# A change to a kernel

A Trainium2 kernel in raw Bass. Each change is traced through the code before it is run; then its result is given, and at the end why.

## The inputs

From the reference program:

~~~python
kernel_name = 'mk_sandwich_d1_jaxref_r8_ff4c01'
_drawn_inputs = setup_inputs
def setup_inputs(seed: int=0):
    np.random.seed(seed)
    _w = jnp.asarray
    def _L0_attn_setup():
        import jax, jax.numpy as jnp
        import numpy as np
        B, S, EMB = (2, 256, 512)
        NHEADS, KVHEADS, HEAD_D = (32, 8, 128)
        SPLITS = (NHEADS * HEAD_D, KVHEADS * HEAD_D, KVHEADS * HEAD_D)
        key = jax.random.key(seed)
        k1, k2, k3 = jax.random.split(key, 3)
        q = jax.random.normal(k1, (B, S, EMB), dtype=jnp.float32)
        w_qkv = jax.random.normal(k2, (sum(SPLITS), EMB), dtype=jnp.float32) * 0.02
        w_dense = jax.random.normal(k3, (EMB, NHEADS * HEAD_D), dtype=jnp.float32) * 0.02
        return {'q': q, 'w_qkv': w_qkv, 'w_dense': w_dense}
    _L0_attn_in = _L0_attn_setup()
    def _L0_ffn_setup():
        import jax, jax.numpy as jnp
        import numpy as np
        BS = 128
        FP8_MAX = 448.0
        def act_quant(x):
            T, K = x.shape
            xb = x.reshape(T, K // BS, BS)
            amax = jnp.max(jnp.abs(xb), axis=-1)
            scale = amax / FP8_MAX + 1e-12
            xq = (xb / scale[:, :, None]).reshape(T, K)
            return (xq, scale)
        def linear_dsv3(x, wq, w_scale):
            T, K = x.shape
            N = wq.shape[0]
            xq, xs = act_quant(x)
            xdq = (xq.reshape(T, K // BS, BS) * xs[:, :, None]).reshape(T, K)
            wdq = (wq.reshape(N // BS, BS, K // BS, BS) * w_scale[:, None, :, None]).reshape(N, K)
            return xdq @ wdq.T
        key = jax.random.key(seed)
        ks = jax.random.split(key, 4)
        DIM, INTER = (512, 1792)
        def make_qweight(k, n, m):
            w = jax.random.normal(k, (n, m), dtype=jnp.float32) * 0.02
            wb = w.reshape(n // BS, BS, m // BS, BS)
            amax = jnp.max(jnp.abs(wb), axis=(1, 3))
            scale = amax / FP8_MAX + 1e-12
            wq = (wb / scale[:, None, :, None]).reshape(n, m)
            return (wq, scale)
        x = jax.random.normal(ks[0], (2, 128, DIM), dtype=jnp.float32)
        w1, w1_scale = make_qweight(ks[1], INTER, DIM)
        w3, w3_scale = make_qweight(ks[2], INTER, DIM)
        w2, w2_scale = make_qweight(ks[3], DIM, INTER)
        return {'x': x, 'w1': w1, 'w1_scale': w1_scale, 'w3': w3, 'w3_scale': w3_scale, 'w2': w2, 'w2_scale': w2_scale}
    _L0_ffn_in = _L0_ffn_setup()
    _d = {'L0_attn_q': _L0_attn_in['q'], 'L0_attn_w_qkv': _L0_attn_in['w_qkv'], 'L0_attn_w_dense': _L0_attn_in['w_dense'], 'L0_ffn_w1': _L0_ffn_in['w1'], 'L0_ffn_w1_scale': _L0_ffn_in['w1_scale'], 'L0_ffn_w3': _L0_ffn_in['w3'], 'L0_ffn_w3_scale': _L0_ffn_in['w3_scale'], 'L0_ffn_w2': _L0_ffn_in['w2'], 'L0_ffn_w2_scale': _L0_ffn_in['w2_scale']}
    _x0 = _d['L0_attn_q']
    _d['L0_attn_q'] = jax.random.normal(jax.random.fold_in(jax.random.key(seed), 1), (1, 1024, 512), dtype=_x0.dtype)
    del _x0
    return _d
def setup_inputs(seed=0):
    import zlib
    import numpy as np
    out = dict(_drawn_inputs(seed))
    spreads = {}
    factors = {}
    for name, (base, spread) in spreads.items():
        noise = np.random.default_rng([zlib.crc32(name.encode()), seed]).standard_normal(out[name].shape)
        drawn = base * np.exp(spread * noise) if base else spread * noise
        out[name] = jnp.asarray(drawn.astype(out[name].dtype))
    for name, factor in factors.items():
        out[name] = (out[name] * factor).astype(out[name].dtype)
    return out
~~~

## The kernel

This version passes the check below. Parts that the changes do not touch are left out, as marked.

~~~python
from contextlib import ExitStack
import concourse.bass as bass
from concourse import mybir
F32 = mybir.dt.float32
F32R = mybir.dt.float32r
ALU = mybir.AluOpType
ACT = mybir.ActivationFunctionType
AXX = mybir.AxisListType.X
P = 128
BANK = 512
KB = 1024
NEG = -1.0e38
# ... lines 13 to 15 left out
def sandwich_kernel(nc, x, w_v, w_qk, w_dense, w_up, w_down, s_up, s_down, out):
    S, D = x.shape
    G, HG = w_dense.shape[0], w_dense.shape[2]
    KT = D // P
    NT = S // P
    C = w_up.shape[0]
    CW = w_up.shape[3] // 2
    CB = CW // P
    SCALE = float(P) ** -0.5
    TPB = BANK // P
    T = G * NT
# ... lines 27 to 31 left out
    LAST = ORDER[:NT - 2] + [ORDER[NT - 1], ORDER[NT - 2]]
    TILES = ORDER * (G - 1) + LAST
# ... lines 34 to 41 left out
        return ("q", 2 * r * HG + head), ("q", (2 * r + 1) * HG + head)
    VALUES = ([(i, 0) for i in range(NT)] + [(i, 1) for i in range(NT // 2, NT)] + [(i, 1) for i in range(NT // 2)])
# ... lines 44 to 49 stand in the diff
    POOL_LOW = {4: (), 5: (), 6: (), 7: (3,)}
    def swaps(t):
# ... lines 52 to 63 left out
    def step_items(t):
        s, g, items, following, two = t % NT, t // NT, [], t < T - 1, p_banks(t) == 2
        last = g == G - 1
# ... lines 67 to 110 left out
        elif s in (4, 6):
# ... lines 112 to 117 left out
    def pair_items(t):
        g, s, last = t // NT, t % NT, TILES[t]
# ... lines 120 to 138 left out
        items += [("Y", t + 1, 0), far[0], ("E", t + 3, 3), last_turns[0], ("Y", t + 1, 1), far[1], last_turns[1],
                  ("Y", t + 1, 2), far[2], last_turns[2], ("Y", t + 1, 3), far[3], last_turns[3], ("A", t + 1)]
        return [item for item in items if item]
    ATTENTION = [item for t in range(2) for item in step_items(t)]
    for t in SWAPPED:
# ... lines 144 to 152 stand in the diff
                ("PV", 2, 0): 3.8, ("S", 2, 0): -23.5, ("S", 2, 1): -20, ("S", 2, 2): -27.1, ("S", 2, 3): -12.1,
                ("Y", 2, 0): 7.8, ("Y", 2, 1): 1.4, ("P", 3, 0, 0): -28.1, ("P", 3, 1, 0): -2.3, ("PV", 3, 1): 5.9,
                ("PV", 3, 3): -8.3, ("PV", 3, 4): -2.3, ("PV", 3, 6): -4.8, ("S", 3, 0): -11.4, ("S", 3, 2): -9.6,
                ("S", 3, 3): -10.6, ("Y", 3, 0): 16.7, ("Y", 3, 1): 11.1, ("P", 4, 0, 0): 12.2, ("P", 4, 0, 1): -39,
                ("P", 4, 0, 2): -5.5, ("PV", 4, 0): 5.7, ("PV", 4, 1): 9.3, ("S", 4, 0): -20.8, ("S", 4, 1): -17.3,
                ("S", 4, 2): -21, ("Y", 4, 3): -4.4, ("Y", 5, 0): 3.2, ("Y", 5, 2): 4.6, ("Y", 5, 3): 2.3,
# ... lines 159 to 198 left out
    def in_order(moves):
# ... lines 200 to 206 left out
        return [*ATTENTION[:first], *(waiting[pairs[k][0]].pop() for k in sorted(range(len(pairs)), key=place)),
# ... lines 208 to 211 left out
    SOFT = {item: k for k, item in enumerate([(0, u) for u in range(HG)] + [item[1:] for item in ATTENTION if item[0] == "S"])}
    assert list(SOFT)[HG:] == [item[1:] for item in ATTENTION if item[0] == "E"]
    LAST_SCORE = [max(SOFT[t, u] for u in range(HG)) for t in range(T)]
    ACT_NORMS = {("P", 59, 1, 3): [("square_y", 0), ("norm_y", 0)], ("P", 60, 0, 0): [("square_x1", 0), ("square_y", 1)],
                 ("E", 61, 2): [("square_y", 2)], ("E", 62, 2): [("norm_y", 1)],
                 ("P", 61, 1, 1): [("square_y", 3), ("norm_y", 2)], ("P", 61, 1, 3): [("square_x1", 1)],
                 ("P", 62, 0, 1): [("square_y", 4)], ("P", 62, 1, 0): [("square_x1", 2)],
                 ("P", 62, 1, 1): [("norm_y", 3)], ("P", 62, 1, 3): [("norm_x1", 0)], ("P", 63, 0, 0): [("norm_x1", 1)],
# ... lines 220 to 227 stand in the diff
                 ("E", 62, 0): [("offset_x1", 0), ("offset_y", 2)], ("E", 62, 1): [("sum_y", 3)],
                 ("A", 60): [("sum_y", 4), ("offset_x1", 1)], ("P", 62, 0, 0): [("offset_y", 3)],
                 ("E", 63, 0): [("offset_y", 4)], ("A", 61): [("scales", 0)], ("P", 63, 0, 0): [("sum_y", 5)],
# ... lines 231 to 237 stand in the diff
                  ("E", 59, 0): [("up_0", 3)], ("E", 59, 3): [("up_0", 4), ("up_0", 5)], ("E", 60, 2): [("root_y", 0)],
# ... lines 239 to 255 left out
    with ExitStack() as ctx:
        base = -(-nc.sbuf_base // 64) * 64
        def at(name, kb, shape, dt=F32):
            return nc.alloc_sbuf_tensor_at(name, shape, dt, offset=base + int(kb * KB))
        def sem(name):
            return ctx.enter_context(nc.semaphore(name))
        PARTS = ("hi", "lo")
# ... lines 263 to 285 left out
        oT = [at(f"oT_{p}", 72 + 2 * n, [P, BANK], F32R) for n, p in enumerate(PARTS)]
        kT = [[at(f"kT{e}_{p}", (198, 76)[e] + 4 * n, [P, S], F32R) for n, p in enumerate(PARTS)] for e in range(2)]
        y = at("y", 84, [P, NT, D])
        qT = [[at(f"qT{e}_{p}", 150 + 4 * e + 2 * n, [P, HG * P], F32R) for n, p in enumerate(PARTS)] for e in range(3)]
        q_raw = [at(f"q_raw{e}", 178 + 2 * e, [P, HG * P]) for e in range(2)]
        raw_wd = at("raw_wd", 134, [P, HG, D])
# ... lines 292 to 298 stand in the diff
        x1 = at("x1", 198, [P, NT, D])
        spare = [214 * KB]
        def small(name, shape):
            count = 1
            for n in shape[1:]:
# ... lines 304 to 309 left out
        ident = small("ident", [P, P])
# ... lines 311 to 319 left out
        amax, qs, qr = (small(n, [P, 2, KT]) for n in ("amax", "qs", "qr"))
        hmax, hs, hr = (small(n, [P, 2, CB]) for n in ("hmax", "hs", "hr"))
        g_sb = mask[:, 0:2 * CW].rearrange("p (s c) -> p s c", s=2)
        h_sb = mask[:, 2 * CW:4 * CW].rearrange("p (s c) -> p s c", s=2)
# ... lines 324 to 329 stand in the diff
        psOY = ctx.enter_context(nc.psum_tensor("psOY", [P, 2, BANK], F32))
        psO, psY = psOY[:, 0, :], psOY[:, 1, :]
        quad_bank = [psT[:, 0, :], psT[:, 1, :], psO, psY]
        x_in = [sem(f"x_in{i}") for i in range(NT)]
        scales_in = sem("scales_in")
        wv0_in = [sem(f"wv0_in{k}") for k in range(KT)]
        wv1_in = sem("wv1_in")
        raw_in = [sem(f"raw_in{e}") for e in range(2)]
        v_out = [sem(f"v_out{e}") for e in range(3)]
        outA, outB = sem("outA"), sem("outB")
        kv_in = [sem(f"kv_in{e}") for e in range(2)]
        q_in = [sem(f"q_in{e}") for e in range(2)]
        swap_out, swap_in = [sem(f"swap_out{u}") for u in range(HG)], [sem(f"swap_in{u}") for u in range(HG)]
        swap_turned, swap_hi, swap_lo, swap_hi_pool, swap_lo_pool = (sem(n) for n in ("swap_turned", "swap_hi", "swap_lo",
                                                                                      "swap_hi_pool", "swap_lo_pool"))
        wd_in, ffn_in, out_done, ffn_free = sem("wd_in"), sem("ffn_in"), sem("out_done"), sem("ffn_free")
        const_ready = sem("const_ready")
        pool_passed, dve_passed, pool_step, ffn_step = (sem(n) for n in ("pool_passed", "dve_passed", "pool_step",
                                                                         "ffn_step"))
        wv_hi, wv_lo_pool, wv_lo_dve = sem("wv_hi"), sem("wv_lo_pool"), sem("wv_lo_dve")
        stat_x, rstd_x, offset_x, xn_ready = (sem(n) for n in ("stat_x", "rstd_x", "offset_x", "xn_ready"))
        x_full, x_hi, x_lo, x32_ready = (sem(n) for n in ("x_full", "x_hi", "x_lo", "x32_ready"))
        vu_full, vu_done = sem("vu_full"), sem("vu_done")
        tsum_ready, tf_hi, tf_lo = sem("tsum_ready"), sem("tf_hi"), sem("tf_lo")
        ssum_ready, wa_hi, wa_lo, ws_hi, ws_lo = (sem(n) for n in ("ssum_ready", "wa_hi", "wa_lo", "ws_hi", "ws_lo"))
        p_full, w_done, a_done = sem("p_full"), sem("w_done"), sem("a_done")
        q_hi, q_lo, kv_hi, kv_lo = (sem(n) for n in ("q_hi", "q_lo", "kv_hi", "kv_lo"))
        wd_ready = sem("wd_ready")
        stat_fin, rstd_fin = sem("stat_fin"), sem("rstd_fin")
        mean_y, var_y, rstd_y, off_y, yn_ready = (sem(n) for n in ("mean_y", "var_y", "rstd_y", "off_y", "yn_ready"))
        mean_x, x1_ready, var_x1, rstd_x1, off_x1, x1n_ready = (sem(n) for n in ("mean_x", "x1_ready", "var_x1", "rstd_x1",
                                                                                "off_x1", "x1n_ready"))
        own_step, xn1_ready = sem("own_step"), sem("xn1_ready")
        t_full, t_hi, t_done = sem("t_full"), sem("t_hi"), sem("t_done")
        s_full, s_done, e_done, r_done, p_ready = (sem(n) for n in ("s_full", "s_done", "e_done", "r_done", "p_ready"))
        o_full, o_hi, o_done, y_full, y_done = (sem(n) for n in ("o_full", "o_hi", "o_done", "y_full", "y_done"))
        scaled, up_ready, down_ready = sem("scaled"), sem("up_ready"), sem("down_ready")
# ... lines 367 to 372 stand in the diff
            return t[:, :, i * P:(i + 1) * P]
        def x_rows(t, i):
            first = 2 * B11 if i < NT // 2 else 2 * T4
            return t[:, first:first + KT, i % TPB * P:(i % TPB + 1) * P]
# ... lines 377 to 406 left out
        def _(sp):
# ... lines 408 to 480 left out
            for t in range(2, T):
# ... lines 482 to 491 left out
                if n == 4 and g + 1 < G:
                    if g >= 1:
                        sp.wait_ge(o_full, g * NT)
# ... lines 495 to 497 left out
                if t == T - NT + 2:
# ... lines 499 to 501 left out
                if t == T - NT + 3:
# ... lines 503 to 512 stand in the diff
                else:
# ... lines 514 to 517 left out
        def _(pool):
# ... lines 519 to 524 left out
            def values_weight(f, k):
                pool.wait_ge(wv_hi, f * KT + k + 1)
# ... lines 527 to 566 left out
            def norm_head(t, h):
# ... lines 568 to 571 left out
                nc.gpsimd.tensor_scalar(row, row, rsum[:, column(t, h)], 1.0, ALU.mult, ALU.mult).then_inc(p_ready, 1)
# ... lines 573 to 578 left out
            def prepare(c, slot, k):
# ... lines 580 to 586 left out
                scales = table[:, bass.ds(col, n)].unsqueeze(2).broadcast_to([P, n, P])
                step = c * (2 * PIECES) + 2 * k
                nc.gpsimd.tensor_tensor(blocks, blocks, scales, ALU.mult).then_inc(ffn_step, 1)
                pool.wait_ge(ffn_step, step + 1)
                wait_apart()
                nc.gpsimd.tensor_scalar(hi, source, 1.0, 1.0, ALU.mult, ALU.mult).then_inc(ffn_step, 1)
                pool.wait_ge(ffn_step, step + 2)
                low(lo, source, hi).then_inc(done, 1)
                if k == PIECES - 1:
# ... lines 596 to 609 stand in the diff
            def residual(n):
                i = LAST[n]
# ... lines 612 to 614 left out
            def norms(kind, n):
# ... lines 616 to 621 left out
                elif kind == "up_0":
                    if n == 0:
                        pool.wait_ge(o_full, T - NT - 1)
# ... lines 625 to 629 left out
                elif kind == "up_1":
                    if n == 0:
                        pool.wait_ge(ffn_in, 64)
                        pool.wait_ge(o_full, T)
# ... lines 634 to 640 stand in the diff
                            pool.wait_ge(gu_full, c * NT)
                        if i == KT:
# ... lines 643 to 650 stand in the diff
                if s >= 1:
                    i = LAST[s - 1]
                    pool.wait_ge(z_ready, s)
                    nc.gpsimd.tensor_tensor(x1[:, i, :], x1[:, i, :], y[:, i, :], ALU.add).then_inc(fin_ready, 1)
            nc.gpsimd.memset(half[:], -0.5).then_inc(const_ready, 1)
            nc.gpsimd.memset(ident[:], 0.0).then_inc(const_ready, 1)
# ... lines 657 to 695 left out
            for u in range(HG - 1):
                nc.gpsimd.memset(probs_short[:, u, BANK - SPAN * (HG - 1 - u):BANK], 0.0).then_inc(const_ready, 1)
# ... lines 698 to 700 left out
            for u in range(HG - 1):
                nc.gpsimd.memset(probs_long[:, u, S - SPAN * (HG - 1 - u):S], 0.0).then_inc(const_ready, 1)
            for item in with_norms(in_order(POOL_MOVES), POOL_NORMS):
# ... lines 704 to 711 left out
                    lo_of_swap(*args)
                elif kind == "D":
# ... lines 714 to 720 stand in the diff
                        nc.gpsimd.memset(masks[u][:], 0.0).then_inc(const_ready, 1)
                        pool.wait_ge(const_ready, MASKS + 3 * u + 1)
                        nc.gpsimd.memset(end[:, u + 1:HG, :], NEG).then_inc(const_ready, 1)
                        nc.gpsimd.tensor_scalar(end[:, u, :], mask[:, S - SPAN:S], 1.0, 1.0, ALU.mult,
                                                ALU.mult).then_inc(const_ready, 1)
                elif kind == "zeros":
                    pool.wait_ge(swap_lo, low_count(T, False))
                    if low_count(T, True):
                        pool.wait_ge(swap_lo_pool, low_count(T, True))
                    for u in range(HG - 1):
                        nc.gpsimd.memset(probs_mid[:, u, mid - SPAN * (HG - 1 - u):mid], 0.0).then_inc(const_ready, 1)
                elif kind in NORM_KINDS:
                    norms(*item)
            with pool.Fori(0, (C - 3) // 2) as r:
                for e in range(2):
# ... lines 736 to 742 stand in the diff
            def normalise_x(i):
                act.wait_ge(offset_x, i + 1)
                nc.scalar.activation(xt[:, i, :], xt[:, i, :], ACT.Identity, bias=nmean[:, i:i + 1],
                                     scale=rstd[:, i:i + 1]).then_inc(xn_ready, 1)
            def values_weight(f, k):
# ... lines 748 to 751 left out
                nc.scalar.copy(wv[0][:, k, f * BANK:(f + 1) * BANK], raw[f][:, k, :]).then_inc(wv_hi, 1)
            def hi_of_x(i):
                act.wait_ge(x_full, i + 1)
                bank = psS[:, i % 4 // 2, i % 2 * BANK:(i % 2 + 1) * BANK]
                nc.scalar.copy(x_rows(xf[0], i), bank.rearrange("p (k c) -> p k c", c=P)).then_inc(x_hi, 1)
            def take_values(u):
# ... lines 758 to 760 left out
                nc.scalar.copy(vout[:, u % 3, :], quad_bank[u % 4]).then_inc(vu_done, 1)
# ... lines 762 to 821 left out
            def hi_of_xn1(i):
                act.wait_ge(t_full, T_ATT + i + 1)
                nc.scalar.copy(tile_of(xn1T[0], LAST[i]),
                               psT[:, i % 2, :].rearrange("p (a b) -> p a b", b=P)).then_inc(t_hi, 1)
# ... lines 826 to 834 stand in the diff
            act.wait_ge(const_ready, 1)
            nc.scalar.copy(half[:, 1:2], half[:, 0:1])
# ... lines 837 to 885 left out
            for item in with_norms(in_order(ACT_MOVES), ACT_NORMS):
# ... lines 887 to 897 left out
                elif kind == "O":
                    act.wait_ge(o_full, args[0] + 1)
                    nc.scalar.copy(by_head(oT[0]), from_units(psO)).then_inc(o_hi, 1)
                elif kind == "X":
                    hi_of_xn1(*args)
# ... lines 903 to 919 stand in the diff
            def link(instruction):
# ... lines 921 to 923 left out
            def lo_part(dst, source, hi):
                return nc.vector.tensor_tensor(dst, source, hi.bitcast(F32), ALU.subtract)
# ... lines 926 to 938 left out
            def x_offset(i):
                dve.wait_ge(rstd_x, i + 1)
                nc.vector.tensor_scalar(nmean[:, i:i + 1], mv[:, i, 0:1], rstd[:, i:i + 1], -1.0, ALU.mult,
                                        ALU.mult).then_inc(offset_x, 1)
# ... lines 943 to 1037 left out
            def tile_scales(n):
                tile, slot = y[:, LAST[n], :], n % 2
# ... lines 1040 to 1043 left out
                for b in range(KT):
                    block_ = tile[:, b * P:(b + 1) * P]
                    last = nc.vector.tensor_scalar(block_, block_, qr[:, slot, b:b + 1], qs[:, slot, b:b + 1], ALU.mult,
                                                   ALU.mult)
                last.then_inc(xn1_ready, 1)
            def lo_of_xn1(i):
                hi, lo = (tile_of(t, LAST[i]) for t in xn1T)
                dve.wait_ge(t_hi, T_ATT + i + 1)
# ... lines 1052 to 1057 stand in the diff
                block_max(h_sb[:, slot, :], hmax[:, slot, :]).then_inc(h_step, 1)
                dve.wait_ge(h_step, 2 * n + 1)
# ... lines 1060 to 1068 stand in the diff
                nc.vector.tensor_tensor(tile, psOY[:, s % 2, :], tile, ALU.add).then_inc(d_done, 1)
            x_statistics(0)
# ... lines 1071 to 1090 left out
            for q in range(QUADS):
# ... lines 1092 to 1124 left out
                nc.vector.tensor_tensor(cB[:, 0:BANK], u3[:], quad_bank[1], ALU.subtract).then_inc(w_done, 1)
# ... lines 1126 to 1128 left out
                nc.vector.tensor_tensor(cA[:, BANK:S], quad_bank[3], u2[:], ALU.add).then_inc(w_done, 1)
            inverse_sum(0, 2)
            inverse_sum(0, 3)
            for item in with_norms(in_order(DVE_MOVES), DVE_NORMS):
# ... lines 1133 to 1143 left out
                elif kind == "A":
                    add_projection(*args)
                elif kind == "O":
                    dve.wait_ge(o_hi, args[0] + 1)
# ... lines 1148 to 1166 stand in the diff
                    statistics(y[:, LAST[s], :], s, mv, stat_fin)
                if s >= 1:
                    tile = y[:, LAST[s - 1], :]
                    dve.wait_ge(rstd_fin, s)
                    normalise(tile, tile, mv, rstd, s - 1).then_inc(z_ready, 1)
                if s == NT:
                    dve.wait_ge(z_ready, NT)
                    nc.vector.tensor_tensor(x1[:, LAST[s - 1], :], x1[:, LAST[s - 1], :], tile,
# ... lines 1175 to 1189 stand in the diff
        def _(pe):
            def product(dst, pieces, start=True, stop=True, resumed=False):
                terms = [t for lhs, rhs in pieces for t in split_passes(lhs, rhs)]
                for k, (a, b) in enumerate(terms):
                    last = nc.tensor.matmul(dst, a, b, start=(start and k == 0), stop=(stop and k == len(terms) - 1),
                                            skip_group_check=resumed)
                return last
            def turn_tile(bank, src):
                for m in range(KT):
                    last = nc.tensor.transpose(bank[:, m * P:(m + 1) * P], src[:, m * P:(m + 1) * P], ident[:])
# ... lines 1200 to 1203 left out
            def turn_x(i):
# ... lines 1205 to 1207 left out
                turn_tile(psS[:, i % 4 // 2, i % 2 * BANK:(i % 2 + 1) * BANK], xt[:, i, :]).then_inc(x_full, 1)
            def values(u):
# ... lines 1210 to 1215 left out
                for k in range(KT):
# ... lines 1217 to 1220 left out
                    last = product(quad_bank[u % 4], [([x_rows(t, i)[:, k, :] for t in xf],
# ... lines 1222 to 1255 left out
            def scores(t, h):
# ... lines 1257 to 1263 left out
                at_, key, slot = score_offset(n), 0, SOFT[t, h] % 2
                queries = [u[:, h * P:(h + 1) * P] for u in qT[t % 3]]
                if swapped(t, h):
                    for c, lo in ((0, BANK - n // 2), (2, BANK)):
                        m = TILES[t] if c == 2 and h < 2 else TILES[t] + 1
                        dst = psS[:, slot, lo:lo + n // 2].rearrange("p (c k x) -> p c k x", c=2, x=SPAN)[:, :, 0:m]
                        last = product(dst, [(queries, [u[:, 0:n].rearrange("p (k c x) -> p c k x", c=HG,
                                                                            x=SPAN)[:, c:c + 2, 0:m] for u in kT[e]])])
                    key = n
                while key < n:
                    cols = max(2 * P, min(BANK - (at_ + key) % BANK, n - key))
                    last = product(psS[:, slot, at_ + key:at_ + key + cols],
# ... lines 1276 to 1278 left out
            def turn_probs(item):
# ... lines 1280 to 1290 left out
                for j in range(b * TPB, min((b + 1) * TPB, TILES[t] + 1)):
                    last = nc.tensor.transpose(bank[:, (j % TPB) * P:(j % TPB + 1) * P],
                                               whole_row(t, h)[:, j * P:(j + 1) * P], ident[:])
                last.then_inc(t_full, 1)
            def weighted_values(t, j):
# ... lines 1296 to 1311 left out
                for k, (a, b) in enumerate(split_passes([u[:, j, :] for u in v[t // NT % 2]], [u[:, j, :] for u in pT_of(t)])):
                    last = nc.tensor.matmul(psO, a, b, start=(j == 0 and k == 0), stop=(j == i and k == 2))
                if j == i:
                    last.then_inc(o_full, 1)
            def output_share(t, h):
# ... lines 1317 to 1325 left out
                for k, (a, b) in enumerate(terms):
                    last = nc.tensor.matmul(psY, a, b, start=(h == 0 and k == 0), stop=(h == HG - 1 and k == 2))
                if h == HG - 1:
                    last.then_inc(y_full, 1)
# ... lines 1330 to 1334 left out
            def gate_up(n, slot, i, up):
                if not isinstance(n, int) or n >= 2:
# ... lines 1337 to 1357 stand in the diff
            warm(13)
# ... lines 1359 to 1367 left out
            for item in in_order(PE_MOVES):
# ... lines 1369 to 1379 left out
                elif kind == "GU":
                    if args == [0]:
                        pe.wait_ge(up_ready, KT)
                        pe.wait_ge(s_done, T * HG)
                    pe.wait_ge(t_done, T_ATT + args[0] + 1)
                    gate_up(args[0], args[0] % 2, LAST[args[0]], up_w[0])
                elif kind == "DN":
# ... lines 1387 to 1395 stand in the diff
                    parity = (m // NT + 1) % 2
# ... lines 1397 to 1409 stand in the diff
    import numpy as np
    from concourse.bass_utils import run_bass_kernel_spmd
    x = np.ascontiguousarray(L0_attn_q)[0]
    S, D = x.shape
    KT, G, HG, C = D // P, 8, 4, 7
# ... lines 1415 to 1428 left out
    F = w1.shape[0]
    CW = F // C
    CB = CW // P
# ... lines 1432 to 1437 left out
    arrays, args = {}, []
# ... lines 1439 to 1446 left out
~~~

## The check

Each version is built for the chip and then run in the instruction-level simulator with its race detector on. The run must end, and the outputs must be finite and agree with the reference within bounds. A version can fail by a data race, a semaphore race, a deadlock, NaN or inf, wrong values, a read of memory that it has not written, or a refusal by the build. The simulator fills memory that was never written with NaN and refuses most reads of bytes that still belong to an earlier tile.

## Change 1, to the kernel above

~~~diff
--- before.py
+++ after.py
@@ -44,6 +44,8 @@
     def p_banks(t):
         return (TILES[t] + TPB) // TPB
     PIECES_KV = 4
+    LAG, RING = 3, 4
+    LAST_TURNS = 2
     SPAN = P // HG
     SWAPPED = range(3, T - NT, 2)
     SWAPS = {4: (3, 2, 1), 5: (3, 2, 1), 6: (3, 2, 1), 7: (3, 2, 1, 0)}
@@ -144,9 +146,9 @@
         ATTENTION += pair_items(t - 2)
     ATTENTION += [("PV", T - NT - 1, j) for j in range(TILES[T - NT - 1] + 1)] + [("O", T - NT - 1)]
     ATTENTION += [item for t in range(T - NT, T) for item in step_items(t)]
-    ATTENTION += [("X", 1), ("GU", 0), *[("Y", T - 1, h) for h in range(HG)], ("A", T - 1), ("X", 2), ("GU", 1), ("TH", 0)]
+    ATTENTION += [("X", 1), ("GU", 0), *[("Y", T - 1, h) for h in range(HG)], ("A", T - 1), ("X", 2), ("GU", 1)]
     for n in range(2, NT):
-        ATTENTION += [("X", n + 1)] * (n + 1 < NT) + [("GU", n), ("DN", n - 2), ("TH", n - 1)]
+        ATTENTION += [("X", n + 1)] * (n + 1 < NT) + [("GU", n)] + [("DN", n - LAG)] * (n >= LAG) + [("TT", n - 2), ("TH", n - 2)]
     PE_MOVES = {("P",): 0.6, ("P", 0, 0, 0): -15.9, ("P", 0, 0, 1): -11.4, ("P", 0, 0, 2): -12.6, ("P", 0, 0, 3): -4.4,
                 ("S", 0, 0): -26.7, ("S", 0, 1): -16, ("S", 0, 2): -20, ("Y", 0, 2): 1.2, ("S", 1, 0): -12.9,
                 ("Y", 1, 0): 2.9, ("Y", 1, 1): 5.1, ("P", 2, 0, 0): -13.6, ("P", 2, 0, 1): -10.8, ("P", 2, 0, 3): -0.6,
@@ -220,8 +222,8 @@
                  ("P", 63, 0, 1): [("square_x1", 3), ("square_y", 5)], ("P", 63, 0, 2): [("norm_y", 4)],
                  ("O", 63): [("norm_x1", 2)],
                  ("X", 1): [("norm_x1", 3), ("norm_y", 5), ("square_x1", 4), ("square_y", 6)],
-                 ("GU", 0): [("norm_x1", 4)], ("GU", 1): [("square_x1", 5)], ("TH", 0): [("norm_y", 6)],
-                 ("GU", 2): [("square_y", 7)], ("DN", 0): [("norm_x1", 5)], ("GU", 3): [("norm_y", 7), ("square_x1", 6)],
+                 ("GU", 0): [("norm_x1", 4)], ("GU", 1): [("square_x1", 5), ("norm_y", 6)],
+                 ("GU", 2): [("square_y", 7), ("norm_x1", 5)], ("GU", 3): [("norm_y", 7), ("square_x1", 6)],
                  ("X", 5): [("norm_x1", 6)], ("GU", 4): [("square_x1", 7)], ("X", 6): [("norm_x1", 7)]}
     DVE_NORMS = {("S", 60, 1): [("means", 0), ("sum_y", 0)], ("A", 58): [("sum_y", 1), ("offset_y", 0)],
                  ("P", 60, 0, 2): [("sum_y", 2)], ("S", 62, 1): [("offset_y", 1)],
@@ -231,7 +233,7 @@
                  ("P", 63, 0, 1): [("scales", 1)], ("P", 63, 0, 3): [("offset_x1", 2)],
                  ("O", 63): [("offset_x1", 3), ("offset_y", 5), ("sum_y", 6)], ("X", 1): [("scales", 2)],
                  ("GU", 0): [("offset_x1", 4)], ("A", 63): [("scales", 3)], ("X", 2): [("sum_y", 7), ("offset_y", 6)],
-                 ("GU", 1): [("offset_x1", 5)], ("TH", 0): [("scales", 4)], ("GU", 2): [("offset_y", 7)],
+                 ("GU", 1): [("offset_x1", 5), ("scales", 4)], ("GU", 2): [("offset_y", 7)],
                  ("X", 4): [("scales", 5)], ("GU", 3): [("offset_x1", 6)], ("X", 5): [("scales", 6)],
                  ("GU", 4): [("offset_x1", 7)], ("X", 6): [("scales", 7)]}
     POOL_NORMS = {("A", 55): [("up_0", 0)], ("E", 58, 0): [("up_0", 1)], ("E", 58, 2): [("up_0", 2)],
@@ -292,7 +294,9 @@
         xn1T = [at(f"xn1T_{p}", 100 + 16 * n, [P, KT, S], F32R) for n, p in enumerate(PARTS)]
         raw_up = at("raw_up", 134, [P, KT, 2 * CW])
         raw_down = at("raw_down", 142, [P, CB, D])
-        hT = [at(f"hT_{p}", 146 + 2 * n, [P, 2, CW], F32R) for n, p in enumerate(PARTS)]
+        hT = [at(f"hT_{p}", 16 + 4 * n, [P, RING, CW], F32R) for n, p in enumerate(PARTS)]
+        hidden = at("hidden", 24, [P, RING, CW])
+        hidden_turned = at("hidden_turned", 28, [P, 2, CW])
         up_w = [[at(f"up{e}_{p}", (162, 0)[e] + 8 * n, [P, KT, 2 * CW], F32R) for n, p in enumerate(PARTS)]
                 for e in range(2)]
         down_w = [at(f"down_{p}", 182 + 8 * n, [P, 2 * CB, D], F32R) for n, p in enumerate(PARTS)]
@@ -324,6 +328,7 @@
         v_scr = nc.dram_tensor("v_scr", [G, P, NT, P], F32, kind="Internal").ap()
         k_scr = nc.dram_tensor("k_scr", [G, P, S], F32, kind="Internal").ap()
         q_scr = nc.dram_tensor("q_scr", [G * HG, P, S], F32, kind="Internal").ap()
+        h_scr = nc.dram_tensor("h_scr", [RING, P, CW], F32, kind="Internal").ap()
         p_scr = nc.dram_tensor("p_scr", [HG, P, S], F32, kind="Internal").ap()
         psS = ctx.enter_context(nc.psum_tensor("psS", [P, 2, S], F32))
         psT = ctx.enter_context(nc.psum_tensor("psT", [P, 2, BANK], F32))
@@ -367,6 +372,7 @@
         gu_full, g_done, h_made, h_step, h_scaled, h_ready = (sem(n) for n in ("gu_full", "g_done", "h_made", "h_step",
                                                                               "h_scaled", "h_ready"))
         ht_full, ht_hi, ht_done, d_full, d_done = (sem(n) for n in ("ht_full", "ht_hi", "ht_done", "d_full", "d_done"))
+        h_out, h_in, h_turned = sem("h_out"), [sem(f"h_in{e}") for e in range(2)], sem("h_turned")
         z_ready, fin_ready, last_ready = sem("z_ready"), sem("fin_ready"), sem("last_ready")
         block = ctx.enter_context(nc.Block())
         def tile_of(t, i):
@@ -503,10 +509,31 @@
                     sp.wait_ge(o_full, (G - 1) * NT)
                     for i in LAST:
                         sp.dma_start(x1[:, i, :], x[i * P:(i + 1) * P, :]).then_inc(x_in[i], 16)
-            with sp.Fori(1, C) as c:
+            def load_chunk(c):
                 sp.wait_ge(ffn_free, c)
                 sp.dma_start(raw_up[:], w_up[c]).then_inc(ffn_in, 16)
                 sp.dma_start(raw_down[:], w_down[c]).then_inc(ffn_in, 16)
+            def swap_hidden(n, m):
+                slot = m % RING
+                sp.wait_ge(h_ready, n + 1)
+                sp.dma_start(h_scr[slot], hidden[:, slot, :]).then_inc(h_out, 16)
+                sp.wait_ge(h_out, 16 * n + 16)
+                for c in range(HG):
+                    sp.dma_start(hidden[c * SPAN:(c + 1) * SPAN, slot, :].rearrange("q (a x) -> q a x", a=HG),
+                                 h_scr[slot, :, c * CW // HG:(c + 1) * CW // HG].rearrange("(a q) x -> q a x", a=HG)
+                                 ).then_inc(h_in[m % 2], 16)
+            load_chunk(1)
+            for i in range(NT):
+                if i == KT + CB:
+                    load_chunk(2)
+                swap_hidden(i, i)
+            with sp.Fori(0, (C - 3) // 2) as r:
+                for m in range(2 * NT):
+                    if m % NT == KT + CB:
+                        load_chunk(2 * r + 3 + m // NT)
+                    swap_hidden((2 * NT) * r + NT + m, NT + m)
+            for n in range((C - 2) * NT, C * NT - LAST_TURNS):
+                swap_hidden(n, n % (2 * NT))
             for s, i in enumerate(LAST):
                 if s < NT - 1:
                     sp.wait_ge(fin_ready, s + 1)
@@ -596,14 +623,21 @@
                     pool.wait_ge(up_ready, c * KT + KT)
                     pool.wait_ge(down_ready, c * CB + CB)
                     pool.sem_inc(ffn_free, 1)
-            def quantise_hidden(n, slot):
+            def quantise_hidden(n, m):
                 pool.wait_ge(h_scaled, n + 1)
+                if not isinstance(n, int) or n >= RING:
+                    pool.wait_ge(h_turned, n - (RING - 1))
                 wait_apart()
+                tile = hidden[:, m % RING, :]
                 for b in range(CB):
-                    block_ = h_sb[:, slot, b * P:(b + 1) * P]
-                    last = nc.gpsimd.tensor_scalar(block_, block_, hr[:, slot, b:b + 1], hs[:, slot, b:b + 1], ALU.mult,
-                                                   ALU.mult)
+                    to = tile[:, b * P:(b + 1) * P]
+                    if not isinstance(n, int) or n < C * NT - LAST_TURNS:
+                        to = tile.rearrange("p (c b x) -> p b c x", c=HG, b=CB)[:, b]
+                    last = nc.gpsimd.tensor_scalar(to, columns_of(h_sb[:, m % 2, b * P:(b + 1) * P], to),
+                                                   hr[:, m % 2, b:b + 1], hs[:, m % 2, b:b + 1], ALU.mult, ALU.mult)
                 last.then_inc(h_ready, 1)
+            def columns_of(block_, like):
+                return block_ if len(like.shape) == 2 else block_.rearrange("p (c x) -> p c x", c=HG)
             def inverse_deviation(rs, var, n, squared, done):
                 pool.wait_ge(squared, n + 1)
                 nc.gpsimd.tensor_tensor(rs[:, n:n + 1], var[:, n:n + 1], half[:, 0:1], ALU.pow).then_inc(done, 1)
@@ -634,7 +668,7 @@
                     prepare(1, 1, n)
             def feed_forward_chunk(c, slot, following):
                 for i in range(NT):
-                    quantise_hidden(c * NT + i, i % 2)
+                    quantise_hidden(c * NT + i, (0 if slot == 0 else NT) + i)
                     if following:
                         if i == 0:
                             pool.wait_ge(ffn_in, 32 * c + 64)
@@ -643,8 +677,8 @@
                             pool.wait_ge(d_full, c * NT)
                         if i < PIECES:
                             prepare(c + 1, 1 - slot, i)
-                    elif i >= 2:
-                        finish(i - 2)
+                    elif i >= LAG:
+                        finish(i - LAG)
             def finish(s):
                 if s < NT:
                     inverse_root(rstd, mv, s, stat_fin, rstd_fin)
@@ -714,7 +748,9 @@
                     for h in (0, 1):
                         split_dense(args[0], 2 * args[1] + h)
                 elif kind == "GU":
-                    quantise_hidden(args[0], args[0] % 2)
+                    if args[0] == 0:
+                        pool.wait_ge(o_full, T)
+                    quantise_hidden(args[0], args[0])
                 elif kind == "mask":
                     for u in range(HG - 1):
                         end = masks[u][:, :, 2 * P - SPAN:2 * P]
@@ -736,7 +772,7 @@
                     feed_forward_chunk(2 * r + 1 + e, (1 + e) % 2, True)
             feed_forward_chunk(C - 2, 1, True)
             feed_forward_chunk(C - 1, 0, False)
-            for s in (NT - 2, NT - 1):
+            for s in range(NT - LAG, NT + 0):
                 finish(s)
         @block.scalar
         def _(act):
@@ -826,9 +862,14 @@
             def silu_gate(n, slot):
                 act.wait_ge(gu_full, n + 1)
                 nc.scalar.activation(g_sb[:, slot, :], psS[:, slot, 0:CW], ACT.Silu).then_inc(g_done, 1)
-            def hi_of_hidden(n, slot):
-                act.wait_ge(ht_full, n + 1)
-                nc.scalar.copy(hT[0][:, slot, :], psS[:, slot, BANK:BANK + CW]).then_inc(ht_hi, 1)
+            def hi_of_hidden(n, m):
+                act.wait_ge(h_turned, n + 1)
+                if not isinstance(n, int) or n >= RING:
+                    act.wait_ge(d_full, n - (RING - 1))
+                nc.scalar.copy(hT[0][:, m % RING, :], hidden_turned[:, m % 2, :]).then_inc(ht_hi, 1)
+            def hi_of_last(n, slot):
+                act.wait_ge(ht_full, n - (C * NT - LAST_TURNS) + 1)
+                nc.scalar.copy(hT[0][:, n % RING, :], psS[:, slot, BANK:BANK + CW]).then_inc(ht_hi, 1)
             def copy_down(n):
                 act.wait_ge(d_full, n + 1)
                 nc.scalar.copy(y[:, LAST[n], :], psOY[:, n % 2, :]).then_inc(d_done, 1)
@@ -903,17 +944,21 @@
                 elif kind == "GU":
                     silu_gate(args[0], args[0] % 2)
                 elif kind == "TH":
-                    hi_of_hidden(args[0], args[0] % 2)
+                    hi_of_hidden(args[0], args[0])
                 elif kind == "DN":
                     copy_down(*args)
                 elif kind in NORM_KINDS:
                     norms(*item)
-            with act.Fori(0, (C - 1) // 2) as r:
+            with act.Fori(0, (C - 3) // 2) as r:
                 for m in range(2 * NT):
                     n = (2 * NT) * r + NT + m
                     silu_gate(n, m % 2)
-                    hi_of_hidden(n - 1, (m - 1) % 2)
-            hi_of_hidden(C * NT - 1, (C * NT - 1) % 2)
+                    hi_of_hidden(n - 2, NT + m - 2)
+            for n in range((C - 2) * NT, C * NT):
+                silu_gate(n, n % 2)
+                hi_of_hidden(n - 2, n - 2)
+            for n in range(C * NT - LAST_TURNS, C * NT):
+                hi_of_last(n, n % 2)
         @block.vector
         def _(dve):
             own = [0]
@@ -1052,6 +1097,8 @@
                 lo_part(lo, psT[:, i % 2, :].rearrange("p (a b) -> p a b", b=P), hi).then_inc(t_done, 1)
             def make_hidden(n, slot):
                 dve.wait_ge(g_done, n + 1)
+                if not isinstance(n, int) or n >= 2:
+                    dve.wait_ge(h_ready, n - 1)
                 nc.vector.tensor_tensor(h_sb[:, slot, :], psS[:, slot, CW:2 * CW], g_sb[:, slot, :],
                                         ALU.mult).then_inc(h_made, 1)
                 dve.wait_ge(h_made, n + 1)
@@ -1060,9 +1107,19 @@
                 block_scale(hs[:, slot, :], hmax[:, slot, :]).then_inc(h_step, 1)
                 dve.wait_ge(h_step, 2 * n + 2)
                 nc.vector.reciprocal(hr[:, slot, :], hs[:, slot, :]).then_inc(h_scaled, 1)
-            def lo_of_hidden(n, slot):
+            def turn_hidden(n, m, loads):
+                dve.wait_ge(h_in[m % 2], loads)
+                if not isinstance(n, int) or n >= 2:
+                    dve.wait_ge(ht_done, n - 1)
+                nc.vector.transpose(hidden_turned[:, m % 2, :].rearrange("p (k a q) -> p a k q", k=CB, a=HG),
+                                    hidden[:, m % RING, :].rearrange("p (a k x) -> p a k x", a=HG, k=CB)
+                                    ).then_inc(h_turned, 1)
+            def lo_of_hidden(n, m):
                 dve.wait_ge(ht_hi, n + 1)
-                lo_part(hT[1][:, slot, :], psS[:, slot, BANK:BANK + CW], hT[0][:, slot, :]).then_inc(ht_done, 1)
+                lo_part(hT[1][:, m % RING, :], hidden_turned[:, m % 2, :], hT[0][:, m % RING, :]).then_inc(ht_done, 1)
+            def lo_of_last(n, slot):
+                dve.wait_ge(ht_hi, n + 1)
+                lo_part(hT[1][:, n % RING, :], psS[:, slot, BANK:BANK + CW], hT[0][:, n % RING, :]).then_inc(ht_done, 1)
             def add_down(n, s):
                 dve.wait_ge(d_full, n + 1)
                 tile = y[:, LAST[s], :]
@@ -1148,19 +1205,22 @@
                     lo_part(by_head(oT[1]), from_units(psO), by_head(oT[0])).then_inc(o_done, 1)
                 elif kind == "X":
                     lo_of_xn1(*args)
-                    if args[0] >= NT - 2:
+                    if args[0] >= NT - LAG:
                         link(nc.vector.memset(y[:, LAST[args[0]], :], 0.0))
                 elif kind == "GU":
                     make_hidden(args[0], args[0] % 2)
+                elif kind == "TT":
+                    turn_hidden(args[0], args[0], 16 * HG * (args[0] // 2 + 1))
                 elif kind == "TH":
-                    lo_of_hidden(args[0], args[0] % 2)
+                    lo_of_hidden(*args, *args)
                 elif kind in NORM_KINDS:
                     norms(*item)
-            dve.wait_ge(d_done, NT - 2)
-            def feed_forward_step(n, m):
+            dve.wait_ge(d_done, NT - LAG)
+            def feed_forward_step(n, m, loads):
+                turn_hidden(n - 2, m - 2, loads)
                 make_hidden(n, m % 2)
-                lo_of_hidden(n - 1, (m - 1) % 2)
-                add_down(n - 2, (m - 2) % NT)
+                lo_of_hidden(n - 2, m - 2)
+                add_down(n - LAG, (m - LAG) % NT)
             def finish(s):
                 if s < NT:
                     dve.wait_ge(d_done, (C - 1) * NT + s + 1)
@@ -1175,15 +1235,19 @@
                                             ALU.add).then_inc(last_ready, 1)
             with dve.Fori(0, (C - 3) // 2) as r:
                 for m in range(2 * NT):
-                    feed_forward_step((2 * NT) * r + NT + m, m)
+                    feed_forward_step((2 * NT) * r + NT + m, NT + m, (16 * HG * NT) * r + 16 * HG * ((NT + m) // 2))
             for m in range(2 * NT):
-                feed_forward_step((C - 2) * NT + m, m)
-                if m == 2 * NT - 1:
-                    lo_of_hidden(C * NT - 1, 1)
-                if m - 2 >= NT:
-                    finish(m - 2 - NT)
-            for s in (NT - 2, NT - 1):
-                add_down((C - 1) * NT + s, s)
+                n = (C - 2) * NT + m
+                feed_forward_step(n, n, 16 * HG * (n // 2))
+                if m - LAG >= NT:
+                    finish(m - LAG - NT)
+            for s in range(NT - LAG, NT):
+                n = (C - 1) * NT + s
+                if s == NT - LAG:
+                    lo_of_last(n + 1, (n + 1) % 2)
+                if s == NT - LAG + 1:
+                    lo_of_last(n + 1, (n + 1) % 2)
+                add_down(n, s)
                 finish(s)
             finish(NT)
         @block.tensor
@@ -1337,21 +1401,19 @@
                     pe.wait_ge(h_made, n - 1)
                 product(psS[:, slot, 0:BANK], [([t[:, m, i * P:(i + 1) * P] for t in xn1T], [t[:, m, :] for t in up])
                                                for m in range(KT)]).then_inc(gu_full, 1)
-            def turn_hidden(n, slot):
+            def turn_last(n, slot):
                 pe.wait_ge(h_ready, n + 1)
-                if not isinstance(n, int) or n >= 2:
-                    pe.wait_ge(ht_done, n - 1)
                 for m in range(CB):
                     last = nc.tensor.transpose(psS[:, slot, BANK + m * P:BANK + (m + 1) * P],
-                                               h_sb[:, slot, m * P:(m + 1) * P], ident[:])
+                                               hidden[:, n % RING, m * P:(m + 1) * P], ident[:])
                 last.then_inc(ht_full, 1)
-            def down(n, slot, weights):
+            def down(n, m, weights):
                 pe.wait_ge(ht_done, n + 1)
                 if not isinstance(n, int) or n >= 2:
                     pe.wait_ge(d_done, n - 1)
-                product(psOY[:, slot, :], [([t[:, slot, m * P:(m + 1) * P] for t in hT],
-                                            [t[:, weights * CB + m, :] for t in down_w])
-                                           for m in range(CB)]).then_inc(d_full, 1)
+                product(psOY[:, m % 2, :], [([t[:, m % RING, k * P:(k + 1) * P] for t in hT],
+                                             [t[:, weights * CB + k, :] for t in down_w])
+                                            for k in range(CB)]).then_inc(d_full, 1)
             pe.wait_ge(const_ready, 3)
             warm(23)
             turn_x(0)
@@ -1387,9 +1449,7 @@
                     if args == [0]:
                         pe.wait_ge(down_ready, CB)
                         pe.wait_ge(y_done, T)
-                    down(args[0], args[0] % 2, 0)
-                elif kind == "TH":
-                    turn_hidden(args[0], args[0] % 2)
+                    down(args[0], args[0], 0)
             with pe.Fori(0, (C - 1) // 2) as r:
                 for m in range(2 * NT):
                     n = (2 * NT) * r + NT + m
@@ -1397,13 +1457,15 @@
                     if m % NT == 0:
                         pe.wait_ge(up_ready, (2 * KT) * r + (2 + m // NT) * KT)
                     gate_up(n, m % 2, LAST[m % NT], up_w[parity])
-                    if m % NT == 2:
+                    if m % NT == LAG:
                         pe.wait_ge(down_ready, (2 * CB) * r + (2 + m // NT) * CB)
-                    down(n - 2, m % 2, parity if m % NT >= 2 else 1 - parity)
-                    turn_hidden(n - 1, (m - 1) % 2)
-            turn_hidden(C * NT - 1, 1)
-            down(C * NT - 2, 0, (C - 1) % 2)
-            down(C * NT - 1, 1, (C - 1) % 2)
+                    down(n - LAG, NT + m - LAG, parity if m % NT >= LAG else 1 - parity)
+            for n in range(C * NT - LAG, C * NT):
+                if n == C * NT - LAG:
+                    turn_last(n + 1, (n + 1) % 2)
+                if n == C * NT - LAG + 1:
+                    turn_last(n + 1, (n + 1) % 2)
+                down(n, n, (C - 1) % 2)
 def kernel(L0_attn_q, L0_attn_w_qkv, L0_attn_w_dense, L0_ffn_w1, L0_ffn_w1_scale, L0_ffn_w3, L0_ffn_w3_scale,
            L0_ffn_w2, L0_ffn_w2_scale):
     import concourse.bacc as bacc
~~~

### Trace

1. The diff, hunk by hunk.
   - Constants LAG=3, RING=4, LAST_TURNS=2.
   - ATTENTION tail: TH lags by 2, new TT, DN lags by 3.
   - ACT_NORMS and DVE_NORMS: work keyed to TH 0 and DN 0 moves to GU items.
   - SBUF: hT at 16 to 24 KB (four slots), `hidden` at 24 to 28, `hidden_turned` at 28 to 30.
   - DRAM `h_scr`; semaphores `h_out`, `h_in[0..1]`, `h_turned`.
   - SP: `load_chunk`, `swap_hidden`.
   - Pool: `quantise_hidden` writes `hidden`, and finish lags by LAG.
   - ACT: `hi_of_hidden`, `hi_of_last`, loop bounds.
   - DVE: `make_hidden` wait, `turn_hidden`, `lo_of_*`, memset for the last three tiles, loop step.
   - PE: `turn_last`, `down` with ring slots, loop tail.

2. Sizes: C=7, NT=8, KT=4, CW=256, CB=2, HG=4, SPAN=32. `hT` is 4*256*4 = 4 KB each (16-20, 20-24), `hidden` 24-28, `hidden_turned` 28-30. `up_w[1]` holds 0-16, so the new tiles touch it nowhere. What attention keeps at 16-30 KB is in left-out lines. Pool waits `o_full >= T` before its first write, and DVE and ACT writes follow through `h_in` and `h_turned`. Nothing printed contradicts that wait.

3. Is the transpose right? Pool puts feature b*128+c*32+x at column c*64+b*32+x. The load gives hidden[c*32+q, a*64+b*32+x] = h[token a*32+q, feature b*128+c*32+x]. The DVE 32x32 block transpose, output "p (k a q)", gives hidden_turned[c*32+x, k*128+a*32+q]. That is feature by token per block k, as `down` reads with `k*P:(k+1)*P`. The view shapes match ([P,4,32] on both sides for Pool; [P,4,2,32] for the transpose). The values are right.

4. Buffer reuse in the ring. `quantise_hidden(n)` waits `h_turned >= n-3`, that is turn(n-4). That turn waited for load n-4, so the `hidden` slot and the `h_scr` slot are both free. The load overwrites `hidden` only after `h_out >= 16n+16`, with one store in flight at a time. `hidden_turned[n%2]`: turn(n) waits `ht_done >= n-1`, lo(n-2), which followed hi(n-2). `hT[n%4]`: hi waits `d_full >= n-3`, down(n-4). `h_sb`, `hs` and `hr` are rewritten in make(n) after `h_ready >= n-1`. These close.

5. Last two tiles. SP swaps 0-7, 8-39 and 40-53. Tiles 54 and 55 are written in natural order since `n < C*NT - LAST_TURNS` is false. The PE loop ends with down(52), then turn_last(54), down(53), turn_last(55), down(54), down(55). `hi_of_last` has no `d_full` wait; does it overwrite slot 2 while down(50) reads it? `ht_full >= 1` comes from a transpose issued after down(52), and the Trainium skill's TensorE page states that matmuls complete in program order. Slot 2 is free. DVE: lo_of_last(54), add_down(53), lo_of_last(55), add_down(54), add_down(55), which matches PE without a cycle.

6. Counts. Loop turn(n-2) waits 512r + 64*((8+m)//2). For n=8 that is 256 = 64*4, and tile 6 is the fourth even tile. For n=9 it is 256, and tile 7 is the fourth odd tile. For n=55 it is 64*27, and tile 53 is the 27th odd tile. `d_done`: ACT copies tiles 0-4, DVE waits 5, then adds 5, 6, 7 onto tiles zeroed under `args[0] >= NT - LAG`. At n=8, s=(8-3)%8=5. Final finishes: m=11 gives finish(0) after add_down(48). ACT covers 8-39 then 40-55.

7. Chunk loads. load_chunk(1), load_chunk(2) at tile 6, then 3, 4, 5, 6 at m%8==6. Chunk 3 waits `ffn_free >= 3`, supplied after the sixth piece at tile 13, before tile 14. Down weights: `m % NT >= 3` uses the new parity, and Pool overwrites only after `d_full >= c*NT`. No cycle appears in the steady loop: turn(n-2) needs make(n-2), which has gone.

8. Moved norms. DVE does offset_x1 5 then scales 4 after GU 1; ACT does norm_x1 5 after GU 2. The producers on Pool sit in left-out keys; nothing printed makes a cycle.

9. Shared semaphore `h_in[m % 2]`: tiles n and n+2 both add 64. Can load n+2 be in flight while turn(n) waits? In the loop, `turn_hidden(n - 2, ...)` stands before `make_hidden(n, ...)`. Load n needs h_ready n+1, hence h_scaled n+1 from make(n), after the turn's wait. The loop is ordered.

10. The prologue differs: `[("GU", n)] + ... + [("TT", n - 2), ("TH", n - 2)]`. DVE therefore issues make(2) and only then turn(0), which waits `h_in[0] >= 64`. Follow n=2. make(2) waits `g_done >= 3` and `h_ready >= 1`, and raises h_scaled to 3. Pool quantise(2) has no `h_turned` wait, because n < RING. SP swap_hidden(2) waits `h_ready >= 3`, then `h_out >= 48`, and issues four loads onto `h_in[0]`. Does anything hold them until load 0 has landed or turn(0) has passed? SP never waits on `h_in`; `h_out` counts stores only; PE's gate_up(2) waits on `h_made`; ACT's silu(2) waits on `gu_full`. Nothing does.

11. The wait for 64 can thus be met by a mix of load 0 and load 2 increments. The Trainium skill's DMA page says completion is not FIFO per issuing engine, and that two DMAs in flight on one semaphore can fill each other's count. The same holds for turn(1) with load 3 and for later prologue pairs. The moves of DVE items are partly left out; the diff adds none for GU or TT. In actual timing load 0 is probably done long before, so values would likely be right and only the race check objects.

12. Weighing: layout, ring reuse, tail and counts hold. The uncovered place is the prologue order of GU n before TT n-2, which leaves increments of `h_in` unordered with a wait on it. If the detector takes same-queue DMAs as ordered, the version passes. The forecast is a semaphore race.

Verdict before the run: it fails with a semaphore race (chance of passing: 42 in 100).

### Result

The version passed the check.

## Why change 1 passed

A near version deadlocked:

~~~text
DeadlockException: Deadlock detected!
simulate(): machine quiescent with 31 timeline(s) still parked — deadlock:
  core 0 I-1125: parked on SemWait { wait: SyncWait { sync_type: semaphore, id: 212, ant_name: Some("h_ready"), wait_mode: sem_ge_imm, wait_value: Some(2), wait_reg: None }, receive_overhead_ns: 0 }
  core 0 I-15194: parked on SemWait { wait: SyncWait { sync_type: semaphore, id: 190, ant_name: Some("xn1_ready"), wait_mode: sem_ge_imm, wait_value: Some(5), wait_reg: None }, receive_overhead_ns: 29 }
[cut]
~~~

From that version to this one:

~~~diff
--- before.py
+++ after.py
@@ -223,6 +223,6 @@
                  ("O", 63): [("norm_x1", 2)],
                  ("X", 1): [("norm_x1", 3), ("norm_y", 5), ("square_x1", 4), ("square_y", 6)],
-                 ("GU", 0): [("norm_x1", 4)], ("GU", 1): [("square_x1", 5)], ("TH", 0): [("norm_y", 6)],
-                 ("GU", 2): [("square_y", 7)], ("DN", 0): [("norm_x1", 5)], ("GU", 3): [("norm_y", 7), ("square_x1", 6)],
+                 ("GU", 0): [("norm_x1", 4)], ("GU", 1): [("square_x1", 5), ("norm_y", 6)],
+                 ("GU", 2): [("square_y", 7), ("norm_x1", 5)], ("GU", 3): [("norm_y", 7), ("square_x1", 6)],
                  ("X", 5): [("norm_x1", 6)], ("GU", 4): [("square_x1", 7)], ("X", 6): [("norm_x1", 7)]}
     DVE_NORMS = {("S", 60, 1): [("means", 0), ("sum_y", 0)], ("A", 58): [("sum_y", 1), ("offset_y", 0)],
@@ -234,5 +234,5 @@
                  ("O", 63): [("offset_x1", 3), ("offset_y", 5), ("sum_y", 6)], ("X", 1): [("scales", 2)],
                  ("GU", 0): [("offset_x1", 4)], ("A", 63): [("scales", 3)], ("X", 2): [("sum_y", 7), ("offset_y", 6)],
-                 ("GU", 1): [("offset_x1", 5)], ("TH", 0): [("scales", 4)], ("GU", 2): [("offset_y", 7)],
+                 ("GU", 1): [("offset_x1", 5), ("scales", 4)], ("GU", 2): [("offset_y", 7)],
                  ("X", 4): [("scales", 5)], ("GU", 3): [("offset_x1", 6)], ("X", 5): [("scales", 6)],
                  ("GU", 4): [("offset_x1", 7)], ("X", 6): [("scales", 7)]}
~~~

The fragile place is the normalisation work hung on feed-forward items. The change puts `("TH", n - 2)` after `("GU", n)`, so TH 0 now follows GU 2 and TT 0, and DN 0 follows GU 3. The near version kept `("scales", 4)` and `("norm_y", 6)` on TH 0, and `("norm_x1", 5)` on DN 0.

In its run one wait needs `xn1_ready` 5, which `tile_scales(4)` on DVE supplies; another needs `h_ready` 2, the quantising of tile 1. DVE reached scales 4 only after `lo_of_hidden(0)`, and ACT reached norm_y 6 only after `act.wait_ge(h_turned, n + 1)`. TT 0 itself stands behind make(2) and `("offset_y", 7)` on DVE. Pool likely waited for one of these late norms before its tile 1, closing the cycle. The message is cut and does not name it.

`("GU", 1): [("square_x1", 5), ("norm_y", 6)]`, `("GU", 2): [("square_y", 7), ("norm_x1", 5)]` and `("GU", 1): [("offset_x1", 5), ("scales", 4)]` restore the old places, right after GU 1 and GU 2. The deciding rule comes from the code: an engine meets its waits in list order, so work that others need must not stand behind an item whose wait they can meet only after that work.

On a chip. No chip run of this version is shown, and a pass in the simulator leaves that open.

The trace in hindsight. The forecast was wrong. Steps 10 and 11 assumed that `h_out` says nothing about the loads: "`h_out` counts stores only". Load 2 is issued only after `sp.wait_ge(h_out, 16 * n + 16)` reaches 48, and stores 1 and 2 were issued after load 0. Each store moves 128 partitions on both sides, so it uses all 16 DMA engines. The Trainium skill's DMA page says that an engine's semaphore increment lands only after every earlier write from that engine, across queues. Load 0's data and increments have therefore landed before load 2 starts, and the wait for 64 cannot be met by a mix. The same closes load 1 against load 3. The second half of that page's rule was left unused. Whether the simulator's detector reasons this way is not shown.

Step 8 closed the real risk on "nothing printed makes a cycle". Comparing the old order GU 1, TH 0 and GU 2, DN 0 with the new keys would have shown that the moved norms keep their former places.

To carry over. When a pipeline lag moves an item in an engine's list, check every piece of work keyed to that item, and compare its new place with its old one among its neighbours. For DMAs sharing a semaphore, check whether a waited 16-engine DMA issued between them already orders their increments.
